# A change to a kernel

A Trainium2 kernel in raw Bass. Each change is traced through the code before it is run; then its result is given, and at the end why.

## The inputs

From the reference program:

~~~python
kernel_name = 'mk_decoder_postln_d1_seqx_r4_9bbc1a'
~~~

The reference program's inputs, by name, type and shape:

~~~text
x: float32 [8, 256, 512]
ctx_512: float32 [8, 256, 128]
L0_attn_Wq: float32 [512, 512]
L0_attn_Wk: float32 [512, 128]
L0_attn_Wv: float32 [512, 128]
L0_attn_Wo: float32 [512, 512]
L0_xattn_Wq: float32 [512, 512]
L0_xattn_Wkv_expand: float32 [1024, 128]
L0_xattn_Wout: float32 [512, 512]
L0_ffn_amp_w: float32 [512, 512]
L0_ffn_amp_b: float32 [512]
L0_ffn_ph_w: float32 [512, 512]
L0_ffn_ph_b: float32 [512]
L0_ffn_ent_w: float32 [2, 512, 2048]
L0_ffn_ent_b: float32 [2, 2048]
L0_ffn_ent_pw: float32 [2, 2048, 512]
L0_ffn_ent_pb: float32 [2, 512]
L0_ffn_path_w: float32 [2, 2, 512, 512]
L0_ffn_path_b: float32 [2, 2, 512]
L0_ffn_phase: float32 [2, 2, 512]
L0_ffn_ln3_g: float32 [2, 512]
L0_ffn_ln3_b: float32 [2, 512]
L0_ffn_ln4_g: float32 [2, 512]
L0_ffn_ln4_b: float32 [2, 512]
~~~

## The kernel

This version passes the check below. Parts that the changes do not touch are left out, as marked.

~~~python
from contextlib import ExitStack
import concourse.bass as bass
from concourse import mybir
F32 = mybir.dt.float32
F32R = mybir.dt.float32r
BF16 = mybir.dt.bfloat16
ALU = mybir.AluOpType
ACT = mybir.ActivationFunctionType
AX = mybir.AxisListType
P = 128
B, S, D = 8, 256, 512
L = 128
NH, HD = 16, 32
NKV = 4
KT = D // P
TT = S // P
# ... lines 17 to 21 left out
BT = 4
# ... lines 23 to 30 left out
KV = NKV * HD
OFF_K = 0
OFF_V = OFF_K + KT * KV
OFF_Q = OFF_V + KT * KV
OFF_WO = OFF_Q + KT * D
W_ATT = OFF_WO + KT * D
OFF_CKV, OFF_CQ, OFF_COUT = 0, OFF_Q, OFF_WO
# ... lines 38 to 41 left out
class Plan:
    def __init__(self, full, drained, s_hi=None):
        self.full, self.drained = full + [s_hi], drained + [None]
        self.base = [1] * len(self.full)
        self.count = [0] * len(self.full)
        self.per = [0] * len(self.full)
        self.at = {}
        self.ring = 0
    def after(self, it=0):
        p = Plan(self.full[:-1], self.drained[:-1], self.full[-1])
# ... lines 52 to 55 left out
        self.per = list(self.count)
# ... lines 57 to 59 left out
        self.at[name] = (bank, self.count[bank])
    def take_hi(self, name):
        self.take(("hi", name), len(self.full) - 1)
    def bank(self, name):
        return self.at[name][0]
    def value(self, it, name):
        bank, k = self.at[name]
        return it * self.per[bank] + (self.base[bank] + k)
    def begin(self, eng):
        for sem in self.full + self.drained:
            if sem is not None:
                eng.sem_inc(sem, 1)
class Banks:
    def __init__(self, eng, plan, it):
        self.eng, self.plan, self.it = eng, plan, it
    def wait_free(self, name):
        self.eng.wait_ge(self.plan.drained[self.plan.bank(name)], self.plan.value(self.it, name) - 1)
    def wait_full(self, name):
        self.eng.wait_ge(self.plan.full[self.plan.bank(name)], self.plan.value(self.it, name))
    def wait_hi(self, name):
        self.wait_full(("hi", name))
    def wait_drained(self, name):
        self.eng.wait_ge(self.plan.drained[self.plan.bank(name)], self.plan.value(self.it, name))
    def filled(self, name, ins):
        ins.then_inc(self.plan.full[self.plan.bank(name)], 1)
    def drain(self, name, ins):
        ins.then_inc(self.plan.drained[self.plan.bank(name)], 1)
def wait_alone(eng, sem, value, s_passed):
    eng.wait_ge(sem, value)
    eng.sem_inc(s_passed, 1)
def split_products(t, out, lhs, rhs, kts, first=True, last=True):
# ... lines 91 to 95 left out
def build(nc, A):
    with ExitStack() as whole:
        def sem(name):
            return whole.enter_context(nc.semaphore(name))
        def sb(ctx, name, shape, dt=F32):
            return ctx.enter_context(nc.sbuf_tensor(name, shape, dt))
        banks = [whole.enter_context(nc.psum_tensor(f"bank{i}", [P, 512], F32)) for i in range(8)]
# ... lines 103 to 107 left out
        s_const, s_passed = sem("s_const"), sem("s_passed")
        with ExitStack() as ctx:
            attention_phase(nc, ctx, sb, sem, A, banks, zone, zone_raw, xb0, ident, s_const, s_passed)
        with ExitStack() as ctx:
            ffn_phase(nc, ctx, sb, sem, A, banks, zone, xb0, ident, s_passed)
class Turn:
    def __init__(self, before, own, after, base, r=None, stride=0):
        self.before, self.own, self.after = before, own, after
        self.base, self.r, self.stride = base, r, stride
        self.par = base % 2
        self.unit, self.units = 0, 0
    def lin(self, per, off=0):
        const = per * self.base + off
        return const if self.r is None else self.r * (per * self.stride) + const
    def groups(self, first, per=1, off=0):
        return self.lin(per * NG, per * (first + 1) + off)
    def steps(self):
        return NG if self.own else 2
    def copied_by_scalar(self):
        return (0,) if self.own == "self" else (0, 1)
    def scored(self, i):
        return self.own is not None
    def turned(self, i):
        return i > 0 if self.before is None else (self.own is not None or i == 0)
    def closed(self, i):
        return i > 1 if self.before is None else (self.own is not None or i < 2)
    def group_kind(self, i):
        return self.own if i >= 0 else self.before
    def fillers(self, i):
        own, after = self.own, self.after
# ... lines 138 to 154 stand in the diff
            out[0] += [U, U, ("cq", 2), U]
            if wo == "wo":
                out[1] += [U, ("cq", 3), U, ("wo", 0), ("cv", 0), ("cv", 1), ("x1t", 0), U, ("x1t", 1)]
                out[2] += [U, ("wo", 1), ("ck", 0), U, ("cq", 0)]
                out[3] += [U, U, ("cq", 1), ("ck", 1)]
            else:
                out[1] += [U, ("cq", 3), U, ("cv", 0), ("cv", 1), ("x1t", 0), ("x1t", 1)]
                out[2] += [U, ("wout", 0), ("ck", 0), U, ("cq", 0)]
                out[3] += [U, ("wout", 1), U, ("cq", 1), ("ck", 1)]
        elif own == "cross":
# ... lines 165 to 171 left out
        n = self.unit
        for j, slot in enumerate(out):
            told = []
            for name in slot:
                if name != U:
                    told.append(name)
                    continue
                told.append(("fu", n))
                row = {1: n // 4 * 2 + 3, 3: n // 4 * 2 + 4}.get(n % 4, NL * ET)
                if row < NL * ET:
                    told.append(("sp", row))
                n += 1
# ... lines 184 to 241 stand in the diff
    RR = 3
    raw = sb(ctx, "raw", [P, RR, 2, D])
    GR = 2 * RR
    gate_raw = raw[:, :, :, :].rearrange("p k z d -> p (k z) d")
    xT_raw = raw[:, 1, :, :].rearrange("p z (k s) -> p (z k) s", s=S)
    bias_sum = sb(ctx, "bias_sum", [P, D])
# ... lines 248 to 250 left out
    xT = sb(ctx, "xT", [P, 2, 2, KT, S], F32R)
    ctx_raw = sb(ctx, "ctx_raw", [P, S])
    ctxT = sb(ctx, "ctxT", [P, 2, S], F32R)
    stage = sb(ctx, "stage", [P, HG, 2, S], F32R)
    kstage = sb(ctx, "kstage", [P, 2, 2 * S], F32R)
    K3 = 3 * HD
    q3 = sb(ctx, "q3", [P, NG, HG, S], F32R)
    k3 = sb(ctx, "k3", [P, NG // 2, HG, 2, S], F32R)
    sv = sb(ctx, "sv", [P, 2, TT, KV])
    bias_sums = [bias_sum[:, :], sv[:, :, :, :].rearrange("p b t k -> p (b t k)")]
    cv = sb(ctx, "cv", [P, TT, D])
    PW = S // 2 + S
    UNITS = "ABC"
# ... lines 264 to 269 left out
    rT = sb(ctx, "rT", [P, 2, S])
# ... lines 271 to 278 left out
    mask = sb(ctx, "mask", [P, S])
# ... lines 280 to 288 left out
    s_xT, s_ctx, s_x, s_x1 = sem("s_xT"), sem("s_ctx"), sem("s_x"), sem("s_x1")
    s_xo = sem("s_xo")
    s_x0, s_xh, s_xs = sem("s_x0"), sem("s_xh"), sem("s_xs")
    s_ch, s_cs = sem("s_ch"), sem("s_cs")
    s_qst = [sem(f"s_qst{i}") for i in range(HG)]
    s_kst = sem("s_kst")
    s_S, s_max, s_exp, s_T = sem("s_S"), sem("s_max"), sem("s_exp"), sem("s_T")
    s_cp = [sem(f"s_cp{u}") for u in "ABC"]
    s_rden, s_wide = sem("s_rden"), sem("s_wide_r")
    s_O, s_rT, s_o = sem("s_O"), sem("s_rT"), sem("s_o")
# ... lines 299 to 305 stand in the diff
        pr.count(pro.at, pro.hi_at, name)
    first = Turn(None, "self", "self", 0)
    selfs = [Turn("self", "self", "self", 1), Turn("self", "self", "self", 2)]
    last_self = Turn("self", "self", "cross", B - 1)
    first_cross = Turn("self", "cross", "cross", B)
    crosses = [Turn("cross", "cross", "cross", n) for n in range(B + 1, 2 * B - 1)]
    last_cross = Turn("cross", "cross", None, 2 * B - 1)
    flush = Turn("cross", None, None, 2 * B)
    ROUNDS = (B - 2) // 2
    unit_at, unit_turn = 0, {}
    for ts in ([first], selfs, [last_self], [first_cross], *([t] for t in crosses), [last_cross], [flush]):
        for t in ts:
            if len(ts) == 2:
                t.r, t.rounds, t.stride = 0, ROUNDS, 2
            t.unit = unit_at
            t.fillers(0)
            unit_at += t.units
            for i in range(t.steps()):
                unit_turn.update({name[1]: t for name in t.fillers(i) if name[0] == "fu"})
        pr.turn(ts)
    assert unit_at == 2 * ET * NL
    def every_turn(eng, body):
# ... lines 328 to 338 left out
    U = len(UNITS)
# ... lines 340 to 370 left out
    with nc.Block() as block:
        @block.sync
        def _(q):
            xT_of = A["xT"].rearrange("(k p) (b s) -> b p k s", p=P, b=B)
            ctx_of = A["ctxT"].rearrange("p (b s) -> b p s", b=B)
            x_of, x1_of, x2_of = (A[n].rearrange("b (t p) d -> b p t d", p=P) for n in ("x", "x1", "x2"))
            def load_weights(n):
                k = w_raw[n].shape[1] // A[n].shape[1]
                q.dma_start(w_raw[n].rearrange("p (k n) -> p k n", k=k), A[n].rearrange("(k p) n -> p k n", p=P)).then_inc(s_wraw[n], 16)
# ... lines 380 to 386 left out
            def load_row(row):
# ... lines 388 to 391 left out
                for z, n in enumerate(("ent_wT", "ent_pw")):
                    q.dma_start(raw[:, row % RR, z, :], A[n][l, kt * P:(kt + 1) * P, :]).then_inc(s_fraw[row % RR], 16)
            def load_gate(g):
# ... lines 395 to 400 left out
                q.dma_start(gate_raw[:, g % GR, :], A["gate_w"][w, c * P:(c + 1) * P, :]).then_inc(s_graw[g % GR], 16)
            def sum_out(t, n):
# ... lines 403 to 405 left out
                q.dma_start(A["fd"][l, 0][:, m, :], acc[:, m, :]).then_inc(s_fd[m], 16)
                if m == KT - 1:
                    wait_alone(q, s_fb, ET * (l + 1), s_passed)
                    q.dma_start(A["fd"][l, 0][:, KT, :], bias_sums[l]).then_inc(s_fd[KT], 16)
            def path_index(t):
                return t.par, (t.base // 2 if t.r is None else t.r + t.base // 2)
            def load_path(t):
                wait_alone(q, s_pst, t.lin(16), s_passed)
                l, k = path_index(t)
                q.dma_start(pair, A["path_w"][l][k]).then_inc(s_pw, 16)
            def store_path(t):
                wait_alone(q, s_pc, t.lin(1, 1), s_passed)
                l, k = path_index(t)
                q.dma_start(A["fd"][l, 1].rearrange("p k d -> k p d")[k], pair[:, 0, :]).then_inc(s_pst, 16)
            q.dma_start(xT_raw, xT_of[0]).then_inc(s_xT, 16)
            q.dma_start(wave16, A["phase"]).then_inc(s_phase, 16)
# ... lines 422 to 424 left out
            def store(t):
                wait_alone(q, s_norm, t.lin(TT), s_passed)
                to = x1_of[t.lin(1, -1)] if t.before == "self" else x2_of[t.lin(1, -1 - B)]
                q.dma_start(to, xres[:, :, :]).then_inc(s_xo, 16)
                wait_alone(q, s_xo, t.lin(16), s_passed)
            def stack_q(t, name, n):
# ... lines 431 to 433 left out
                if n.base > 0:
                    wait_alone(q, s_S, n.lin(U * NG, U * (i + 1 - NG)), s_passed)
                for row, part in enumerate((0, 1, 0)):
                    q.dma_start(q3[row:K3:3, i, :, :].bitcast(F32), stage[:, i, part, :].bitcast(F32)).then_inc(s_qst[i], 16)
            def stack_k(t, name, n):
# ... lines 439 to 441 left out
                if kind == "sk" and n.base > 1:
                    wait_alone(q, s_S, n.lin(U * NG, -U * NG), s_passed)
                if kind == "ck":
                    wait_alone(q, s_S, n.lin(U * NG, U * (2 * i + 2 - NG)), s_passed)
                for row, part in enumerate((0, 0, 1)):
                    rows = slice(row, K3, 3)
                    if kind == "sk":
                        q.dma_start(k3[rows, n.par, :, 1, :].bitcast(F32), kstage[:, part, 0:S].bitcast(F32)).then_inc(s_kst, 16)
# ... lines 450 to 453 left out
            def stack(t, name):
# ... lines 455 to 457 left out
                elif name[0] in ("sq", "cq"):
# ... lines 459 to 461 left out
            def body(t):
                if t is first:
                    wait_alone(q, s_xs, 1, s_passed)
                    q.dma_start(xT_raw, xT_of[1]).then_inc(s_xT, 16)
                if t is last_self:
# ... lines 467 to 470 left out
                if t in (first_cross, crosses[0]):
                    if t is first_cross:
                        pr.wait_full(q, last_self, ("x1t", TT - 1))
                        q.sem_inc(s_passed, 1)
                    else:
                        wait_alone(q, s_wlo, C_OUTPUTS, s_passed)
                    q.dma_start(x1b[:, :, :], x1_of[t.lin(1, 1 - B)]).then_inc(s_x1, 16)
                if t.own == "cross" and t.after == "cross":
# ... lines 479 to 487 stand in the diff
                    if i == 0 and t is first:
                        load_weights("w_o")
                        q.dma_start(ctx_raw[:, :], ctx_of[0]).then_inc(s_ctx, 16)
                        q.dma_start(eb[:, :].rearrange("p (l k) -> p l k", l=NL), A["ent_b"].rearrange("l p k -> p l k")).then_inc(s_eb, 16)
                        wait_alone(q, s_mod, MOD_LINKS, s_passed)
                        q.dma_start(A["mod"].rearrange("(n p) -> n p", p=P), wave16).then_inc(s_modst, 16)
                    if i == 1 and t is first:
                        wait_alone(q, s_modst, 16, s_passed)
                        q.dma_start(modb, A["mod"].partition_broadcast(P).rearrange("p (n d) -> p n d", d=D)).then_inc(s_modb, 16)
                        q.dma_start(pair, A["path_w"][0][0]).then_inc(s_pw, 16)
                    if i == 2 and t is first:
                        load_piece(0)
                        load_piece(1)
                        q.dma_start(acc[:, :, :], A["path_b"].rearrange("l w d -> (l w d)").partition_broadcast(P).rearrange("p (n d) -> p n d", d=D)).then_inc(s_pb, 16)
                    if i == 1 and t.own == "self" and t.after == "self" and t is not first:
                        load_path(t)
                    if t is last_self and i == 0:
# ... lines 505 to 508 left out
                    if t is last_self and i == 1:
                        for l in range(NL):
                            wait_alone(q, s_pbm, 2 * l + 2, s_passed)
                            q.dma_start(A["fd"][l, 1][:, KT, :], acc[:, NP * l, :]).then_inc(s_pbst, 16)
                        wait_alone(q, s_xs, B, s_passed)
                        for row in range(RR - 1):
                            load_row(row)
                    if t is first_cross and i in (1, 2):
                        if i == 1:
                            pr.wait_full(q, t, ("x1t", TT - 1))
# ... lines 519 to 521 left out
                    if t in crosses[:-1] and i == 2:
                        pr.wait_full(q, t, ("x1t", TT - 1))
                        q.sem_inc(s_passed, 1)
                        q.dma_start(x1b[:, :, :], x1_of[t.lin(1, 2 - B)]).then_inc(s_x1, 16)
# ... lines 526 to 528 left out
                    if t is last_cross and i == 1:
                        for m in range(KT):
                            wait_alone(q, s_fd[m], 16 * NL, s_passed)
                        q.dma_start(acc[:, :, :], A["x2"].rearrange("(n b) (t p) d -> n p (b t) d", p=P, b=BT // TT)[0]).then_inc(s_xb0, 16)
                for i in range(t.steps()):
                    for name in t.fillers(i):
                        if name[0] == "sp":
                            if name[1] == 0:
                                store_path(t)
                                wait_alone(q, s_pst, 16 * B, s_passed)
# ... lines 539 to 555 left out
        def _(g):
# ... lines 557 to 564 left out
            def split(hi, lo, raw, s_h, s_l, n, parts=1):
# ... lines 566 to 573 left out
            HALF = D // 2
            halves = (slice(0, HALF), slice(HALF, D))
            def body(t):
# ... lines 577 to 581 left out
                def split_output(i):
                    n = t.groups(i)
                    wait_alone(g, s_o, n, s_passed)
                    par = t.par if i >= 0 else 1 - t.par
                    split(oT[:, par, 0, i % NG, :], oT[:, par, 1, i % NG, :], o32[:, i % 2, :], s_oh, s_os, n)
                def split_x():
                    wait_alone(g, s_xT, t.lin(16, 32), s_passed)
                    split(xT[:, 1 - t.par, 0, :, :], xT[:, 1 - t.par, 1, :, :], xT_raw, s_xh, s_xs, t.lin(1, 1), parts=KT)
                def split_ctx():
# ... lines 591 to 593 left out
                    wait_alone(g, s_ctx, t.lin(16, 32 - 16 * B), s_passed)
# ... lines 595 to 608 left out
                def gate_lo(n):
                    g.wait_ge(s_ghi, n + 1)
                    for k in range(2):
                        at, of = slice(n * D + k * HALF, n * D + (k + 1) * HALF), halves[k]
                        ins = g.tensor_tensor(gates[:, 1, at], gate_raw[:, n % GR, of], gates[:, 0, at].bitcast(F32), ALU.subtract)
                    ins.then_inc(s_glo, 1)
                def path():
                    n = t.lin(1)
                    wait_alone(g, s_pw, t.lin(16, 16), s_passed)
                    if t is first:
                        g.wait_ge(s_modb, 16)
                    for w in range(NP):
                        for c in halves:
                            ins = g.tensor_tensor(pair[:, w, c], pair[:, w, c], modb[:, NP * t.par + w, c], ALU.mult)
                    ins.then_inc(s_pm, 1)
                    wait_alone(g, s_pm, t.lin(1, 1), s_passed)
# ... lines 625 to 637 left out
                for i in range(t.steps()):
                    if t.turned(i):
                        copies(i - 1)
                    if t.closed(i):
                        split_output(i - 2)
                    if t.own == "self" and i == (2 if t is last_self else 3):
# ... lines 644 to 650 stand in the diff
                            rstd_of(name)
                        elif name[0] == "sp":
                            row_lo(name[1])
                        elif name[0] == "gs":
                            gate_lo(name[1])
                    if i == 1 and t.after == "cross":
# ... lines 657 to 659 left out
        def _(s):
            def weights(first, last):
                for n in range(first, last):
# ... lines 663 to 665 left out
                    else:
                        m = n - OUTPUTS
                        off, (src, s_home, value) = CROSS_PIECES[m][2], piece_home(m)
                        s.wait_ge(s_home, value)
                    s.activation(W[:, 0, off:off + D], src, ACT.Copy).then_inc(s_whi, 1)
            def hi(t, name, out, scale=1.0):
                pr.wait_full(s, t, name)
                src = pr.tile(t, name, banks)[:, 0:512 if len(out.shape) == 3 else out.shape[1]]
                if len(out.shape) == 3:
                    src = src.rearrange("p (k s) -> p k s", k=KT)
                s.activation(out, src, ACT.Copy, scale=scale).then_inc(pr.s_hi, 1)
            def values(t, name, out):
                pr.wait_full(s, t, name)
                pr.drain(t, name, s.activation(out, pr.tile(t, name, banks)[:, 0:out.shape[1]], ACT.Copy))
            def projection(t, name):
                kind, i = name
                if kind in ("sq", "cq"):
                    uses = t.lin(LOADS, LOADS if i < 2 else 0)
# ... lines 684 to 686 left out
                elif kind == "sk":
                    if t.base >= 0:
                        s.wait_ge(s_kst, t.lin(LOADS, LOADS))
                    hi(t, name, kstage[:, 0, 0:S])
                elif kind == "ck":
                    s.wait_ge(s_kst, t.lin(2 * LOADS, LOADS * (B + i) - 2 * LOADS * (B - 1)))
# ... lines 693 to 700 stand in the diff
                    row_hi(i)
                elif kind == "gs":
                    if i == 0:
                        pr.wait_full(s, unit_turn[unit_at - 1], ("fu", unit_at - 1))
                    s.wait_ge(s_graw[i % GR], 16 * (i // GR + 1))
                    s.activation(gates[:, 0, i * D:(i + 1) * D], gate_raw[:, i % GR, :], ACT.Copy).then_inc(s_ghi, 1)
            def row_hi(row):
                if row == 0:
                    s.wait_ge(s_wlo, OUTPUTS)
                if row == 2:
                    s.wait_ge(s_wlo, OUTPUTS + PARKED)
                    s.wait_ge(s_pc, B)
# ... lines 713 to 716 left out
                s.activation(tiles[:, row % 4, 0, :, :], raw[:, row % RR, :, :], ACT.Copy).then_inc(s_fhi, 1)
            s.wait_ge(s_mod, MOD_LINKS - 1)
            s.activation(wave16, wave16, ACT.Sin).then_inc(s_sin, 1)
            s.wait_ge(s_xT, 16)
            s.activation(xT[:, 0, 0, :, :], xT_raw, ACT.Copy).then_inc(s_x0, 1)
            weights(0, QUERIES)
# ... lines 723 to 729 stand in the diff
                            s.wait_ge(s_T, t.groups(i - 2, U, u + 1))
                        s.wait_ge(s_max, t.groups(i - 1, U, u + 1))
                        heads = range(HG) if u == 0 else range(2 * (u - 1), 2 * u)
                        width, qt = (P, 0) if u == 0 else (S, 1)
                        for c, j in enumerate(heads):
                            ins = s.activation(prob[:, u, c * width:(c + 1) * width], banks[u][:, c * width:(c + 1) * width], ACT.Exp,
                                               scale=-1.0, bias=nmax[:, i % 2, qt, j:j + 1], accum_out=den[:, i % 2, qt, j:j + 1])
                        ins.then_inc(s_exp, 1)
                    def copy(u):
                        s.wait_ge(s_T, t.groups(i - 2, U, u + 1))
                        bank = banks[T_BANKS[(U * (i - 1) + u) % 2]]
                        if u == 0:
                            if t.closed(i):
                                s.wait_ge(s_O, t.groups(i - 2))
                            out, src = probT[:, :, 0:P], bank[:, :].rearrange("p (j q) -> p j q", j=HG)
                        else:
                            out, src = probT[:, 2 * (u - 1):2 * u, P:PW], bank[:, :].rearrange("p (j q) -> p j q", j=2)
                        s.activation(out, src, ACT.Copy).then_inc(s_cp[u], 1)
                    for u in range(U):
                        if u in t.copied_by_scalar() and t.turned(i):
# ... lines 750 to 761 stand in the diff
                    for name in t.fillers(i):
                        projection(t, name)
                    if t is first_cross and i == 2:
                        pr.wait_full(s, t, ("wo", TT - 1))
                    weights(*split_at(t, i, False))
            every_turn(s, body)
        @block.vector
        def _(v):
            def weights(first, last):
                for n in range(first, last):
# ... lines 772 to 777 left out
            def lo(t, name, hi, out, scale=1.0):
                pr.wait_hi(v, t, name)
                src = pr.tile(t, name, banks)[:, 0:512 if len(out.shape) == 3 else out.shape[1]]
                if len(out.shape) == 3:
                    src = src.rearrange("p (k s) -> p k s", k=KT)
                pr.drain(t, name, v.scalar_tensor_tensor(out, src, scale, hi.bitcast(F32), ALU.mult, ALU.subtract))
            def projection(t, name):
                kind, i = name
                if kind in ("sq", "cq"):
                    lo(t, name, stage[:, i, 0, :], stage[:, i, 1, :], SCALE)
                elif kind == "sk":
                    lo(t, name, kstage[:, 0, 0:S], kstage[:, 1, 0:S])
                elif kind == "ck":
                    lo(t, name, kstage[:, 0, :], kstage[:, 1, :])
# ... lines 792 to 797 stand in the diff
                    add_unit(t, name)
            def row_bias(row):
                l, kt = divmod(row, ET)
                if row == 0:
                    v.wait_ge(s_eb, 16)
# ... lines 803 to 810 left out
            def add_unit(t, name):
# ... lines 812 to 823 left out
                pr.drain(t, name, ins)
# ... lines 825 to 842 left out
            v.tensor_tensor(xT[:, 0, 1, :, :], xT_raw, xT[:, 0, 0, :, :].bitcast(F32), ALU.subtract).then_inc(s_xs, 1)
# ... lines 844 to 847 left out
            def body(t):
                def maxima(i, u):
                    wait_alone(v, s_S, t.groups(i - 1, U, u + 1), s_passed)
                    width, qt = (P, 0) if u == 0 else (S, 1)
                    for c, j in enumerate(range(HG) if u == 0 else range(2 * (u - 1), 2 * u)):
                        scored = banks[u][:, c * width:(c + 1) * width]
                        ins = v.tensor_tensor_reduce(scored, scored, mask[:, S - width:S], scale=-1.0, scalar=3e38, op0=ALU.add, op1=ALU.min,
                                                     accum_out=nmax[:, i % 2, qt, j:j + 1])
                    ins.then_inc(s_max, 1)
                def probT_tile(i, u):
                    v.wait_ge(s_T, t.groups(i - 1, U, u + 1))
                    bank = banks[T_BANKS[(U * i + u) % 2]]
                    v.tensor_copy(probT[:, 2 * (u - 1):2 * u, P:PW], bank[:, :].rearrange("p (j q) -> p j q", j=2)).then_inc(s_cp[u], 1)
                def reciprocals(i):
                    v.wait_ge(s_exp, t.groups(i, U))
# ... lines 863 to 869 stand in the diff
                    v.tensor_tensor(o32[:, i % 2, :], bank[:, 0:S], rT[:, i % 2, :], ALU.mult).then_inc(s_o, 1)
                def step(i):
                    for u in range(U):
                        if t.scored(i):
# ... lines 874 to 880 stand in the diff
                def add_and_measure(name):
                    kind, i = name
                    n = t.lin(TT, i + 1 - TT)
                    pr.wait_full(v, t, name)
                    v.wait_ge(s_x, t.lin(16))
                    ins = v.tensor_tensor(xres[:, i, :], pr.tile(t, name, banks)[:, :], xres[:, i, :], ALU.add)
                    pr.drain(t, name, ins)
# ... lines 888 to 896 left out
                for i in range(t.steps()):
# ... lines 898 to 902 left out
                    for name in t.fillers(i):
                        if name[0] in ("wo", "wout"):
# ... lines 905 to 907 left out
                        elif name[0] != "gs":
                            projection(t, name)
                    if ready and i == t.steps() - 1:
                        normalise(*ready)
                    weights(*split_at(t, i, False))
            every_turn(v, body)
# ... lines 914 to 931 stand in the diff
                                                  lambda h, c: weight(off, h, c, 0, D), range(KT)))
            def fused(t, name):
                n = name[1]
# ... lines 935 to 941 stand in the diff
                                     lambda h, k: tiles[:, (row + k) % 4, h, 1, :], range(2), last=not starts)
                if starts:
                    ins = t_.matmul(bank[:, cols], ident[:, :], ident[:, :], start=False, stop=True, skip_group_check=True)
                pr.filled(t, name, ins)
            def projection(t, name):
                kind, i = name
                tok, own, nxt = slice(i * P, (i + 1) * P), t.par, 1 - t.par
                if kind == "sk":
                    t_.wait_ge(s_xs, t.lin(1, 2))
                    feature_major(t, name, lambda h, c: W[:, h, OFF_K + c * KV:OFF_K + (c + 1) * KV], lambda h, c: xT[:, nxt, h, c, :], range(KT))
                elif kind == "sv":
                    token_major(t, name, lambda h, c: xT[:, own, h, c, tok], lambda h, c: W[:, h, OFF_V + c * KV:OFF_V + (c + 1) * KV], range(KT), KV)
                elif kind in ("sq", "cq"):
                    par, off = nxt if i < 2 else own, OFF_Q if kind == "sq" else OFF_CQ
                    if kind == "cq" and i == 0:
                        for u in range(TT):
                            pr.wait_drained(t_, t, ("x1t", u))
                    feature_major(t, name, lambda h, c: weight(off, h, c, i * P, P), lambda h, c: xT[:, par, h, c, :], range(KT))
# ... lines 960 to 966 stand in the diff
                    pr.filled(t, name, ins)
                elif kind == "cv":
                    token_major(t, name, lambda h, c: ctxT[:, h, tok], lambda h, c: weight(OFF_CKV, h, 1, 0, D), [0], D)
                elif kind == "fu":
                    fused(t, name)
                elif kind == "wo":
                    project_out(t, name, OFF_WO)
                elif kind == "wout":
                    project_out(t, name, OFF_COUT)
# ... lines 976 to 982 stand in the diff
            t_.wait_ge(s_xs, 1)
            for name in PROLOGUE:
                t_.wait_ge(s_wlo, KEYS if name[0] == "sk" else QUERIES)
                projection(pro, name)
            t_.wait_ge(s_wlo, VALUES)
            t_.wait_ge(s_const, 5)
            def body(t):
                def stacked(i):
                    t_.wait_ge(s_qst[i], t.lin(LOADS, LOADS))
                    if t.own == "self":
                        g = 2 * t.par + 1
                        if i == 0:
                            t_.wait_ge(s_kst, t.lin(LOADS, LOADS))
                    else:
                        g = i
                        if i % 2 == 0:
                            t_.wait_ge(s_kst, t.lin(2 * LOADS, LOADS * (B + i // 2 + 1) - 2 * LOADS * B))
                    return k3[0:K3, g // 2, :, g % 2, :], q3[0:K3, i, :, :]
                def scores(i, u, kh, qh):
                    bank = banks[u]
                    if t.turned(i):
                        t_.wait_ge(s_exp, t.groups(i - 2, U, u + 1))
                    width, at = (P, 0) if u == 0 else (S, P)
                    heads = list(range(HG) if u == 0 else range(2 * (u - 1), 2 * u))
                    for c, j in enumerate(heads):
                        ins = t_.matmul(bank[:, c * width:(c + 1) * width], qh[:, j, at:at + P], kh[:, j, 0:width], start=c == 0, stop=c == len(heads) - 1, skip_group_check=True)
                    ins.then_inc(s_S, 1)
                def transposes(i, u):
                    t_.wait_ge(s_exp, t.groups(i - 1, U, u + 1))
                    if u == 2:
# ... lines 1013 to 1018 stand in the diff
                    ins.then_inc(s_T, 1)
                def outputs(i):
                    n = t.groups(i)
                    bank = banks[O_BANK]
                    g = i % NG
                    own = t.group_kind(i)
                    par = t.par if i >= 0 else 1 - t.par
                    for u in range(U):
                        t_.wait_ge(s_cp[u], n)
                    if t.before or i > 0:
                        t_.wait_ge(s_o, t.groups(i - 1))
                    if i == 0:
                        for u in range(TT):
                            pr.wait_drained(t_, t, ("sv" if own == "self" else "cv", u))
                    for kt in range(2):
                        for j in range(HG):
                            v_ = cv[:, kt, HD * (HG * g + j):HD * (HG * g + j + 1)] if own == "cross" else sv[:, par, kt, HD * j:HD * (j + 1)]
                            t_.matmul(bank[HD * j:HD * (j + 1), kt * P:S], v_, probT[:, j, kt * S:S + kt * P],
# ... lines 1037 to 1040 left out
                    ins.then_inc(s_O, 1)
                for i in range(t.steps()):
# ... lines 1043 to 1051 left out
                    for name in t.fillers(i):
# ... lines 1053 to 1056 left out
                        if name in (("wo", 0), ("wout", 0)):
                            t_.wait_ge(s_wlo, OUTPUTS if name[0] == "wo" else C_OUTPUTS)
# ... lines 1059 to 1076 left out
def ffn_phase(nc, ctx, sb, sem, A, banks, zone, xb0, ident, s_passed):
# ... lines 1078 to 1084 left out
    xT = sb(ctx, "x2T", [P, 2, KT, BT * P], F32R)
# ... lines 1086 to 1122 left out
    full = [sem(f"s3_full{i}") for i in range(8)]
    drained = [sem(f"s3_drained{i}") for i in range(8)]
# ... lines 1125 to 1127 left out
    plan_pro = Plan(full, drained)
# ... lines 1129 to 1147 left out
    with nc.Block() as block:
        @block.sync
        def _(q):
            x2_of = A["x2"].rearrange("(n b) (t p) d -> n p (b t) d", p=P, b=BT // TT)
            q.dma_start(cols[:, :], A["cols"]).then_inc(s_cols, 16)
            def load_stage(n):
                q.dma_start(stage_raw[n], A["fd"][n // 2, n % 2][:, 0:KT, :]).then_inc(s_wraw[n], 16)
            load_stage(0)
            load_stage(1)
            for l in range(NL):
                q.dma_start(sums[:, l, :], A["fd"][l, 0][:, KT, :]).then_inc(s_sums, 16)
                q.dma_start(bias[:, 2 * l + 1, :], A["fd"][l, 1][:, KT, :]).then_inc(s_pbias, 16)
            q.dma_start(ent_bias, A["ent_pb"].rearrange("l d -> (l d)").partition_broadcast(P).rearrange("p (l d) -> p l d", l=NL)).then_inc(s_sums, 16)
            load_stage(2)
            load_stage(3)
            q.dma_start(lng[:, :], A["ln_g"].partition_broadcast(P)).then_inc(s_ln, 16)
            q.dma_start(lnb[:, :], A["ln_b"].partition_broadcast(P)).then_inc(s_ln, 16)
# ... lines 1165 to 1178 left out
        def _(g):
# ... lines 1180 to 1186 left out
            for l in range(NL):
                g.wait_ge(s_wraw[2 * l + 1], 16)
                for c in range(KT):
                    own = stage_raw[2 * l + 1][:, c, c * P:(c + 1) * P]
                    g.tensor_tensor(own, own, ident[:, :], ALU.add).then_inc(s_id, 1)
# ... lines 1192 to 1229 left out
        def _(s):
            s.preload_act_table_set("silu_and_others")
            s.wait_ge(s_c, 4)
            def stage_hi(n):
# ... lines 1234 to 1236 left out
                for c in range(KT):
                    at = (n * KT + c) * D
                    s.activation(W[:, 0, at:at + D], stage_raw[n][:, c, :], ACT.Copy).then_inc(s_whi, 1)
            def x2T_hi(k, i):
                k.wait_full(("xt", i))
                bank = banks[k.plan.bank(("xt", i))][:, :].rearrange("p (k s) -> p k s", k=KT)
                s.activation(xT[:, 0, :, i * P:(i + 1) * P], bank, ACT.Copy).then_inc(s_hi, 1)
            def gates(k, block):
# ... lines 1245 to 1247 left out
                for m in range(KT):
# ... lines 1249 to 1252 left out
                    k.drain(("ph", m), s.activation(wave[:, m % 2, :], banks[k.plan.bank(("ph", m))][:, :], ACT.Tanh, bias=cols[:, KT + m:KT + m + 1]))
# ... lines 1254 to 1258 left out
                    k.drain(("amp", m), s.activation(amp[:, m % 2, :], banks[k.plan.bank(("amp", m))][:, :], ACT.Tanh, bias=half_ampb[:, m:m + 1], scale=0.5))
                    s.wait_ge(s_h0, n)
                    s.activation(hT[:, 0, m, :], wave[:, m % 2, :], ACT.Copy, scale=SQRT_HALF).then_inc(s_h0hi, 1)
# ... lines 1262 to 1270 left out
            def body(b, plan, last):
                k = Banks(s, plan, 0)
                def hT_of(u):
# ... lines 1274 to 1280 left out
                    k.drain(("tr", u), ins)
                    k.wait_drained(("tr", u))
                    i = u % BT
                    s.activation(hT[:, 0, :, i * P:(i + 1) * P], ht[:, u % HT, :, :], ACT.Copy).then_inc(s_hhi, 1)
# ... lines 1285 to 1293 left out
        def _(v):
            def x2T_lo(k, i, n):
                v.wait_ge(s_hi, n)
                bank = banks[k.plan.bank(("xt", i))][:, :].rearrange("p (k s) -> p k s", k=KT)
                k.drain(("xt", i), v.tensor_tensor(xT[:, 1, :, i * P:(i + 1) * P], bank, xT[:, 0, :, i * P:(i + 1) * P].bitcast(F32), ALU.subtract))
# ... lines 1299 to 1305 left out
            def stage_lo(n):
                for c in range(KT):
                    at = (n * KT + c) * D
                    v.wait_ge(s_whi, n * KT + c + 1)
                    v.tensor_tensor(W[:, 1, at:at + D], stage_raw[n][:, c, :], W[:, 0, at:at + D].bitcast(F32), ALU.subtract).then_inc(s_wlo, 1)
# ... lines 1311 to 1315 left out
            for m in range(KT):
# ... lines 1317 to 1319 left out
                if m == 1:
                    v.wait_ge(s_sums, 16 * (NL + 1))
                    for l in range(NL):
                        k.wait_full(("eb", l))
                        k.drain(("eb", l), v.tensor_tensor(bias[:, 2 * l, :], banks[plan_pro.bank(("eb", l))][:, :], ent_bias[:, l, :], ALU.add))
# ... lines 1325 to 1330 left out
            def body(b, plan, last):
# ... lines 1332 to 1341 left out
                def unit(u):
# ... lines 1343 to 1346 left out
                    k.drain(("mm", u), v.tensor_tensor(y[:, i, :], banks[plan.bank(("mm", u))][:, :], bias[:, s_, :], ALU.add))
# ... lines 1348 to 1447 left out
def layout(inputs):
# ... lines 1449 to 1455 left out
    wo = a["attn_Wo"].reshape(NKV, NH // NKV, HD, D).transpose(1, 0, 2, 3).reshape(D, D)
# ... lines 1457 to 1481 left out
def kernel(**inputs):
# ... lines 1483 to 1486 left out
    A = {n: nc.dram_tensor(f"in_{n}", v.shape, mybir.dt.from_np(v.dtype), kind="ExternalInput").ap() for n, v in arrays.items()}
    A["out"] = nc.dram_tensor("out", (B, S, D), F32, kind="ExternalOutput").ap()
    for n, shape in (("x1", (B, S, D)), ("x2", (B, S, D)), ("fd", (NL, 2, P, KT + 1, D)), ("mod", (NL * NP * D,))):
        A[n] = nc.dram_tensor(n, shape, F32, kind="Internal").ap()
# ... lines 1491 to 1493 left out
~~~

## The check

Each version is built for the chip and then run in the instruction-level simulator with its race detector on. The run must end, and the outputs must be finite and agree with the reference within bounds. A version can fail by a data race, a semaphore race, a deadlock, NaN or inf, wrong values, a read of memory that it has not written, or a refusal by the build. The simulator fills memory that was never written with NaN and refuses most reads of bytes that still belong to an earlier tile.

## Change 1, to the kernel above

~~~diff
--- before.py
+++ after.py
@@ -138,17 +138,17 @@
         wo = {"self": "wo", "cross": "wout", None: None}[self.before]
         U, out = ("fu", None), [[], [], [], []]
         if own == "self":
-            out[0] += [("sv", 0), ("sq", 2), ("sv", 1)]
+            out[0] += [("sv", 0), ("sv", 1), ("sq", 2)]
             out[1] += [("sq", 3)]
-            if wo:
-                out[1] += [(wo, 0)]
             if after == "self":
-                out[2] += [("sk", 0), ("sq", 0)]
+                out[1 if wo else 2] += [("sk", 0)]
                 if wo:
+                    out[2] += [(wo, 0)]
                     out[3] += [(wo, 1)]
+                out[2] += [("sq", 0)]
                 out[3] += [("sq", 1)]
             else:
-                out[1] += [("x1t", 0), ("x1t", 1)]
+                out[1] += [("x1t", 0), ("x1t", 1), ("wo", 0)]
                 out[2] += [("ck", 0), ("cq", 0), ("sp", 0), ("sp", 1)]
                 out[3] += [("wo", 1), ("cq", 1), ("ck", 1), ("sp", 2)]
         elif own == "cross" and after:
@@ -184,58 +184,78 @@
             out[j] = told
         self.units = n - self.unit
         return out[i]
+    def borrowed(self, i, j, n):
+        if n < 3 or not self.own:
+            return None
+        unit = {2 if self.own == "self" and i == 0 else 1: 1, 3 if n > 3 else -1: 2}.get(j)
+        return None if unit is None else T_BANKS[(UNITS_OF_STEP * (i - 1) + unit) % 2]
+    def tile_unit(self, name):
+        return next(u for u in (1, 2) if R_BANKS[self.at[name][0]] == T_BANKS[(UNITS_OF_STEP * (self.slot[name] - 1) + u) % 2])
     def products(self):
         return [item for i in range(self.steps()) for item in self.fillers(i) if item[0] not in NO_PRODUCT]
 NO_PRODUCT = ("sp", "gs")
+UNITS_OF_STEP = 3
 PROLOGUE = [("sk", 0), ("sq", 0), ("sq", 1)]
 SPLIT = ("sk", "sq", "ck", "cq", "x1t")
 STACKED = ("sk", "sq", "ck", "cq")
 P_BANKS = (3, 4)
 T_BANKS, O_BANK = (5, 6), 7
+R_BANKS = P_BANKS + T_BANKS
 class Products:
     def __init__(self, full, drained, s_hi):
         self.full, self.drained, self.s_hi = full, drained, s_hi
-        self.made, self.split = 0, 0
+        self.made, self.split, self.turns_taken = [0, 0, 0, 0], 0, 0
     def turn(self, turns):
         rounds = 1 if turns[0].r is None else turns[0].rounds
-        made, split = self.made, self.split
+        made, split, taken = list(self.made), self.split, self.turns_taken
         for t in turns:
-            t.at, t.hi_at = {}, {}
-            for name in t.products():
-                self.count(t.at, t.hi_at, name)
-        per, per_hi = self.made - made, self.split - split
-        assert rounds == 1 or per % 2 == 0
+            t.at, t.hi_at, t.slot, t.past = {}, {}, {}, []
+            for i in range(t.steps()):
+                t.past.append(list(self.made))
+                names = [name for name in t.fillers(i) if name[0] not in NO_PRODUCT]
+                for j, name in enumerate(names):
+                    t.slot[name] = i
+                    self.count(t.at, t.hi_at, name, t.borrowed(i, j, len(names)))
+        per, per_hi = [a - b for a, b in zip(self.made, made)], self.split - split
+        assert rounds == 1 or (self.turns_taken - taken) % 2 == 0
         for t in turns:
             t.per, t.per_hi = per, per_hi
-        self.made, self.split = made + rounds * per, split + rounds * per_hi
-    def count(self, at, hi_at, name):
-        at[name] = self.made
-        self.made += 1
+        self.made, self.split = [a + rounds * b for a, b in zip(made, per)], split + rounds * per_hi
+    def count(self, at, hi_at, name, bank=None):
+        if bank is None:
+            bank = P_BANKS[self.turns_taken % 2]
+            self.turns_taken += 1
+        n = R_BANKS.index(bank)
+        self.made[n] += 1
+        at[name] = n, self.made[n]
         if name[0] in SPLIT:
             self.split += 1
             hi_at[name] = self.split
-    def bank(self, t, name):
-        return t.at[name] % 2
     def value(self, t, name):
-        n = t.at[name] // 2 + 1
-        return n if t.r is None else t.r * (t.per // 2) + n
+        bank, n = t.at[name]
+        return n if t.r is None else t.r * t.per[bank] + n
     def tile(self, t, name, banks):
-        return banks[P_BANKS[self.bank(t, name)]]
+        return banks[R_BANKS[t.at[name][0]]]
     def wait_free(self, eng, t, name):
-        if t.at[name] >= 2:
-            n = t.at[name] // 2
-            eng.wait_ge(self.drained[self.bank(t, name)], n if t.r is None else t.r * (t.per // 2) + n)
+        bank, n = t.at[name]
+        if n > 1:
+            eng.wait_ge(self.drained[bank], n - 1 if t.r is None else t.r * t.per[bank] + n - 1)
+    def wait_past(self, eng, t, i, bank):
+        n = R_BANKS.index(bank)
+        past = t.past[i][n]
+        if past > 0:
+            eng.wait_ge(self.drained[n], past if t.r is None else t.r * t.per[n] + past)
     def wait_full(self, eng, t, name):
-        eng.wait_ge(self.full[self.bank(t, name)], self.value(t, name))
+        eng.wait_ge(self.full[t.at[name][0]], self.value(t, name))
     def wait_hi(self, eng, t, name):
         n = t.hi_at[name]
         eng.wait_ge(self.s_hi, n if t.r is None else t.r * t.per_hi + n)
     def wait_drained(self, eng, t, name):
-        eng.wait_ge(self.drained[self.bank(t, name)], self.value(t, name))
+        eng.wait_ge(self.drained[t.at[name][0]], self.value(t, name))
     def filled(self, t, name, ins):
-        ins.then_inc(self.full[self.bank(t, name)], 1)
+        ins.then_inc(self.full[t.at[name][0]], 1)
     def drain(self, t, name, ins):
-        ins.then_inc(self.drained[self.bank(t, name)], 1)
+        ins.then_inc(self.drained[t.at[name][0]], 1)
 LOADS = 3 * 16
 def attention_phase(nc, ctx, sb, sem, A, banks, zone, zone_raw, acc, ident, s_const, s_passed):
     W = sb(ctx, "w_att", [P, 2, W_ATT], F32R)
@@ -299,7 +319,7 @@
     s_oh, s_os = sem("s_oh"), sem("s_os")
     s_bn, s_agg = sem("s_bn"), sem("s_agg")
     s_var, s_rstd, s_norm = sem("s_var"), sem("s_rstd"), sem("s_norm")
-    pr = Products([sem("s1_full0"), sem("s1_full1")], [sem("s1_drained0"), sem("s1_drained1")], sem("s1_hi"))
+    pr = Products([sem(f"s1_full{i}") for i in range(4)], [sem(f"s1_drained{i}") for i in range(4)], sem("s1_hi"))
     pro = Turn(None, None, "self", -1)
     pro.at, pro.hi_at = {}, {}
     for name in PROLOGUE:
@@ -479,9 +499,6 @@
                     wait_alone(q, s_cs, t.lin(1, 1 - B), s_passed)
                     q.dma_start(ctx_raw[:, :], ctx_of[t.lin(1, 1 - B)]).then_inc(s_ctx, 16)
                 def between(i):
-                    if i == 0 and t.after == "self" and t is not first:
-                        wait_alone(q, s_xs, t.lin(1, 1), s_passed)
-                        q.dma_start(xT_raw, xT_of[t.lin(1, 1)]).then_inc(s_xT, 16)
                     if i == 0 and t.before:
                         src = x_of[t.lin(1, -1)] if t.before == "self" else x1_of[t.lin(1, -1 - B)]
                         q.dma_start(xres[:, :, :], src).then_inc(s_x, 16)
@@ -644,7 +661,7 @@
                         path()
                     if t is last_self and i < NL:
                         path_bias(i)
-                    if i == 1 and t.after == "self":
+                    if i == (1 if t is first else 0) and t.after == "self":
                         split_x()
                     for name in t.fillers(i):
                         if name[0] in ("wo", "wout"):
@@ -693,8 +710,6 @@
                     hi(t, name, kstage[:, 0, :])
                 elif kind == "x1t":
                     hi(t, name, xT[:, 1 - t.par, 0, :, i * P:(i + 1) * P])
-                elif kind == "sv":
-                    values(t, name, sv[:, t.par, i, :])
                 elif kind == "cv":
                     values(t, name, cv[:, i, :])
                 elif kind == "sp":
@@ -723,7 +738,11 @@
             for name in PROLOGUE:
                 projection(pro, name)
             weights(QUERIES, VALUES)
+            xT_of = A["xT"].rearrange("(k p) (b s) -> b p k s", p=P, b=B)
             def body(t):
+                if t.after == "self" and t is not first:
+                    wait_alone(s, s_xs, t.lin(1, 1), s_passed)
+                    s.dma_start(xT_raw, xT_of[t.lin(1, 1)]).then_inc(s_xT, 16)
                 def step(i):
                     def exponentials(u):
                         if t.turned(i):
@@ -750,12 +769,6 @@
                             copy(u)
                         if t.scored(i):
                             exponentials(u)
-                        if u == 0 and t.closed(i):
-                            n = t.groups(i - 2)
-                            s.wait_ge(s_O, n)
-                            if t.before or i > 2:
-                                s.wait_ge(s_o, t.groups(i - 3))
-                            s.activation(rT[:, i % 2, :], banks[O_BANK][:, S:2 * S], ACT.Copy).then_inc(s_rT, 1)
                 for i in range(t.steps()):
                     step(i)
                     weights(*split_at(t, i, True))
@@ -792,6 +805,9 @@
                 elif kind == "x1t":
                     x1T = xT[:, 1 - t.par, :, :, i * P:(i + 1) * P]
                     lo(t, name, x1T[:, 0, :, :], x1T[:, 1, :, :])
+                elif kind == "sv":
+                    pr.wait_full(v, t, name)
+                    pr.drain(t, name, v.tensor_copy(sv[:, t.par, i, :], pr.tile(t, name, banks)[:, 0:KV]))
                 elif kind == "sp":
                     row_bias(i)
                 elif kind == "fu":
@@ -863,7 +879,9 @@
                     v.reciprocal(rden[:, i % 2, :, :], den[:, i % 2, :, :]).then_inc(s_rden, 1)
                 def output(i):
                     n = t.groups(i)
+                    v.wait_ge(s_O, n)
                     bank = banks[O_BANK]
+                    v.tensor_copy(rT[:, i % 2, :], bank[:, S:2 * S]).then_inc(s_rT, 1)
                     v.wait_ge(s_rT, n)
                     if t.before or i >= 2:
                         v.wait_ge(s_os, t.groups(i - 2))
@@ -874,7 +892,7 @@
                             maxima(i, u)
                         if u == 0 and t.turned(i):
                             reciprocals(i - 1)
-                        if u == 1 and t.closed(i):
+                        if u == 0 and t.closed(i):
                             output(i - 2)
                         if u not in t.copied_by_scalar() and t.turned(i):
                             probT_tile(i - 1, u)
@@ -914,18 +932,24 @@
             v.wait_ge(s_norm, B * 2 * TT)
         @block.tensor
         def _(t_):
+            def free(t, name):
+                pr.wait_free(t_, t, name)
+                if t.at[name][0] >= len(P_BANKS):
+                    i = t.slot[name]
+                    if t.before or i > 0:
+                        t_.wait_ge(s_cp[t.tile_unit(name)], t.groups(i - 1))
             def feature_major(t, name, w, src, kts, at=0):
-                pr.wait_free(t_, t, name)
+                free(t, name)
                 pr.filled(t, name, split_products(t_, pr.tile(t, name, banks)[:, 0:S], w, src, kts))
             def token_major(t, name, src, w, kts, width):
-                pr.wait_free(t_, t, name)
+                free(t, name)
                 pr.filled(t, name, split_products(t_, pr.tile(t, name, banks)[:, 0:width], src, w, kts))
             def weight(off, h, row, first_, n):
                 return W[:, h, off + row * D + first_:off + row * D + first_ + n]
             def project_out(t, name, off):
                 kind, i = name
                 par = 1 - t.par
-                pr.wait_free(t_, t, name)
+                free(t, name)
                 if i == 0:
                     t_.wait_ge(s_os, t.lin(NG))
                 pr.filled(t, name, split_products(t_, pr.tile(t, name, banks)[:, :], lambda h, c: oT[:, par, h, c, i * P:(i + 1) * P],
@@ -935,7 +959,7 @@
                 chunk, m = n // KT, n % KT
                 row, cols = 2 * chunk, slice(m * P, (m + 1) * P)
                 starts = chunk % (ET // 2) == 0
-                pr.wait_free(t_, t, name)
+                free(t, name)
                 t_.wait_ge(s_flo, row + 2)
                 bank = pr.tile(t, name, banks)
                 ins = split_products(t_, bank[:, :], lambda h, k: tiles[:, (row + k) % 4, h, 0, cols],
@@ -960,7 +984,7 @@
                 elif kind == "ck":
                     if i == 0:
                         t_.wait_ge(s_cs, t.lin(1, 2 - B))
-                    pr.wait_free(t_, t, name)
+                    free(t, name)
                     for g in (0, 1):
                         ins = split_products(t_, pr.tile(t, name, banks)[:, g * S:(g + 1) * S], lambda h, c: weight(OFF_CKV, h, 0, (2 * i + g) * P, P),
                                              lambda h, c: ctxT[:, h, :], [0], first=g == 0)
@@ -976,7 +1000,7 @@
                 elif kind == "x1t":
                     if i == 0:
                         t_.wait_ge(s_x1, t.lin(16, 32 - 16 * B))
-                    pr.wait_free(t_, t, name)
+                    free(t, name)
                     for c in range(KT):
                         ins = t_.transpose(pr.tile(t, name, banks)[:, c * P:(c + 1) * P], x1b[:, i, c * P:(c + 1) * P], ident[:, :])
                     pr.filled(t, name, ins)
@@ -1013,6 +1037,8 @@
                         t_.wait_ge(s_cp[0], t.groups(i))
                     elif t.before or i > 0:
                         t_.wait_ge(s_cp[u + 1], t.groups(i - 1))
+                    if u < 2:
+                        pr.wait_past(t_, t, i + 1, T_BANKS[(U * i + u) % 2])
                     bank = banks[T_BANKS[(U * i + u) % 2]]
                     for c in range(HG):
                         ins = t_.transpose(bank[:, c * P:(c + 1) * P], prob[:, u, c * P:(c + 1) * P], ident[:, :])
~~~

### Trace

1. Hunks in order.
- `fillers`: in self turns `sv1` precedes `sq2`, `sk` moves to step 1 when a turn came before, `wo0` moves to step 2; in `last_self`, `wo0` follows the `x1t` pair.
- `borrowed`, `tile_unit`, `R_BANKS`, `Products`: products may use PSUM banks 5 and 6, with per-bank counts, `past` and `wait_past`.
- Semaphores: four `s1_full` and four `s1_drained`.
- Sync: the `xT_raw` load leaves `between(0)`; scalar issues it at the start of the body.
- GpSimd: `split_x` at step 0 except in `first`.
- `sv` evacuation moves from scalar to vector.
- The `rT` copy moves from scalar into vector's `output`, which now runs at u=0.
- Tensor: `free` replaces `wait_free`; `transposes` gains `wait_past`.

2. Bank choice, by hand. `first` step 0 has three products; j=2 (`sq2`) gets `T_BANKS[(3*(0-1)+1)%2]`, index -2%2=0, bank 5. Its other steps have at most two, so none is borrowed. Each of `selfs` has 3,2,2,2 products: `sq2` on bank 5, eight on P banks per turn. The assertion on `turns_taken` sees 16, even. `last_self` step 1 is sq3, x1t0, x1t1, wo0: x1t0 on bank 6, wo0 on bank 5; step 3 has cq1 on bank 6. `first_cross` step 0 is fu, fu, cq2, fu: bank 5 for j=1, bank 6 for j=3. The prologue has only R indices 0 and 1, so `free` never touches the missing `pro.slot`.

3. Can a rolled round skip a wait because its first count is zero? `wait_past` skips when `past` is 0, and `wait_free` when n is 1. Entering `selfs`, bank 5 has count 1 from `first`, so its first product is n=2 and waits. Bank 6 has count 0, but its `per` is 0 as well: nothing was ever borrowed there, and skipping is right in every round. For bank 5, per=2: round r, turn 1 step 0 has value 2r+2 and waits for 2r+1. The counts hold.

4. Does a borrowed product overwrite a transpose tile still being copied? In step i tiles of group i-1 use indices 3(i-1), +1, +2. Unit 1 alone holds its bank; units 0 and 2 share the other, unit 2 last. `free` waits `s_cp[tile_unit]` for `t.groups(i - 1)`, that is 4*base+i copies, which includes group i-1. For cross step 2, j=1 takes bank 5 (index 4) and waits cp[1]; j=3 takes bank 6 (index 5) and waits cp[2]. In `first` step 0 there was no earlier tile. Closed by that wait.

5. The reverse: does a transpose overwrite an undrained product? `transposes(i, u)` stands at step i+1 and waits `past[i+1]` for u=0 and u=1, indices 3i and 3i+1, hence both banks. u=2 reuses u=0's bank and follows it. In `first`, `transposes(0,0)` waits drained[2] for 1, the `sq2` of step 0. Split products increment drained on the vector `lo`, which waits for scalar's `hi`; so both readers are finished, and no two engines meet in one bank.

6. Could these waits form a cycle? A product of step i waits for cp[1] or cp[2] of group i-1, made in scalar's or vector's `step(i)`, before their fillers. Those need scores(i), transposes(i-1) and outputs(i-2), none of which needs a filler of step i. `wait_past` needs drains from fillers(i), ahead of step(i+1). Tensor's lines 1043-1051 and 1053-1056 are left out, so their placing of calls cannot be read; they are unchanged in the diff.

7. Vector's `output(i-2)` now precedes `maxima(i,1)`. Its s_O comes from outputs(i-2), needing copies made in step i-1 and s_o of group i-3. Neither needs maxima(i,1). Scalar's copy(0) already waits for that same s_O before `transposes(i-1,2)` can go on. No cycle appears.

8. The `rT` move. `v.wait_ge(s_O, n)` guards the PSUM read; `s_rT` is raised by the copy and waited before the multiply, which closes the same-engine read-after-write that the Trainium skill warns of. The multiply takes one PSUM input and one SBUF input, which is legal. The removed scalar wait `s_o` for i-3 protected the rT slot. Vector's previous output waits `s_os` of that older group before its own multiply, and s_os follows s_o through `split_output`, so the old reader has finished. Tensor rewrites bank 7 only after `s_o`, behind both reads.

9. Did probT lose its guard? `probT_tile(i-1,1)` follows `output(i-2)` in vector's order, and that waits s_O. Scalar's copy(0) keeps its own s_O wait, and the cross u=1 copy follows it. The guard survives.

10. `sv` on vector: it waits full, copies fp32 PSUM to SBUF, and increments drained; `outputs(0)` waits drained for both. Scalar's `projection` has no branch left for it, so it drains only once. The slot `sv[:, t.par]` was last read by tensor two turns back, ahead of this product on the same in-order engine. s_hi numbering follows `fillers`, read by all engines.

11. The x load. Turn 1: scalar waits s_xs≥2 (vector's prologue, then `first`'s split_x) and loads batch 2; gpsimd waits s_xT≥48, three loads. Turn 6: s_xs≥7, batch 7, s_xT≥128. Each load starts only after the previous one was consumed, so increments from two queues never mix. `last_self` loads nothing, and sync still waits s_xs≥8 before reusing `raw`. The issuing queue is ACT, an HWDGE queue.

12. Is `split_x` at step 0 too early for xT[1-par]? Its old contents were read by sv, sq2 and sq3 of the previous turn, steps 0 and 1. `split_output(-2)` precedes it on gpsimd and waits s_o of the previous turn's group 2, whose transposes come in step 3 after those matmuls. PE matmuls complete in program order per the Trainium skill. That orders the write. `sk` at step 1 waits s_xs for `t.lin(1, 2)`, which this split supplies.

13. `sk` earlier: kstage waits s_kst for all prior stackings, and `stack_k` waits s_S≥12*base, the whole previous turn that read k3's slot. `wo0` at step 2 still waits s_os; oT[1-par] is rewritten only behind the next turn's step-2 output, after `wo1`. Cross turns already put `wout0` and `wout1` in steps 2 and 3, though vector's `ready` lines are left out. The xres load loses a preceding s_xs wait, but `store` waits s_xo itself; where `body` calls `store` is left out.

14. Weighing: no fault was found in the printed lines. The riskiest new access is a borrowed product's write into bank 5 or 6, closed before by `t_.wait_ge(s_cp[t.tile_unit(name)], t.groups(i - 1))` and after by `wait_past`. What remains is the unseen tensor ordering in lines 1043-1056, where a deadlock would be the likeliest failure. The forecast is a pass.

Verdict before the run: it passes the check (chance of passing: 77 in 100).

### Result

The version passed the check.

## Why change 1 passed

A near version failed with a data race:

~~~text
PsumBankConflict: PSUM bank conflict (core 0): Activation READ(bank5) and the earlier PE WRITE(bank5) both use PSUM bank 5, partitions 0-31, and nothing orders them: the earlier instruction is PE instruction #88 and engine Activation is only synchronized with PE instructions through #80.
Prior Instruction I-5482 :  PE Matmult out=[dt.float32@bank5_set+384:[[512, 128], [1, 128]]] in=[dt.float32@ident_set:[[128, 128], [1, 128]], dt.float32@prob_set+384:[[1536, 128], [1, 128]]] start_tensor_calc=True stop_tensor_calc=True is_transpose=True tile_size=(128, 128) tile_position=(0, 0)  update:S[s_T]++1
[cut]
~~~

From that version to this one:

~~~diff
--- before.py
+++ after.py
@@ -1038,4 +1038,5 @@
                     elif t.before or i > 0:
                         t_.wait_ge(s_cp[u + 1], t.groups(i - 1))
+                    if u < 2:
                         pr.wait_past(t_, t, i + 1, T_BANKS[(U * i + u) % 2])
                     bank = banks[T_BANKS[(U * i + u) % 2]]
~~~

The riskiest place is the first transpose tile on a borrowed bank. In `first`, `sq2` goes to bank 5, and `transposes(0, 0)` also picks `T_BANKS[(U * i + u) % 2]`, bank 5. Its `s_exp` wait does not help: scalar runs group 0's exponentials in `step(0)`, before the `sq2` copy in that step's fillers. Here `pr.wait_past`, under `if u < 2:`, makes PE wait until `drained[2]` reaches 1. Vector gives that increment in `lo`, which itself waits for scalar's `hi`.

In the near version the missing `if u < 2:` leaves `wait_past` inside `elif t.before or i > 0:`. That is false for group 0 of `first`, so the wait never runs there. The message names a PE transpose from `prob_set+384` into bank 5 that increments `s_T`, which fits the fourth block of unit 0. The Activation instruction is cut from it; likely it is the `hi` read of `sq2`.

The deciding rule is in the Trainium skill's PSUM page and the message: two engines on one bank and quadrant must be ordered, reads included. The opposite order is closed by the `s_cp` wait in `free`. The chip run is not run.

The trace in hindsight. The forecast was right. Step 5 decided it: `transposes(0,0)` waits `drained[2]` for 1.

Step 8 is false in "previous output waits `s_os` of that older group". Output k-1 waits `t.groups(i - 2)`, through group k-3, while the rT slot's older reader is k-2. The slot is covered by vector's `s_O` wait, since `outputs(k)` first waits `s_o` through k-1.

Step 10 is false in "last read by tensor two turns back". `outputs(-2)` and `outputs(-1)` of the previous turn read that slot through `1 - t.par`; they still precede the new product on PE.

Steps 6 and 13 rested partly on left-out lines: tensor's call order, `stack_k`'s `n`, and where `store` is called. The pass settles the deadlock doubt for the simulator only.

To carry over. When products borrow transpose banks, check that the wait for the product's drain also runs for the very first tile, where a guard such as `t.before or i > 0` is false. Read its indentation as well as its count.
